# A change to a kernel

A Trainium2 kernel in raw Bass. Each change is traced through the code before it is run; then its result is given, and at the end why.

## The inputs

The reference program's inputs, by name, type and shape:

~~~text
x: float32 [4, 1024, 1024]
fside_BxSxS_0: float32 [4, 1024, 1024]
cond_512: float32 [4, 256]
L0_cond_w: float32 [1024]
L0_cond_u: float32 [1024]
L0_ffn_workspace: float32 [16, 1024]
L0_ffn_compete_w: float32 [16, 1024]
L0_ffn_compete_b: float32 [16]
L0_ffn_write_w: float32 [1024, 1024]
L0_ffn_write_b: float32 [1024]
L0_ffn_in_proj_w: float32 [3072, 1024]
L0_ffn_in_proj_b: float32 [3072]
L0_ffn_out_proj_w: float32 [1024, 1024]
L0_ffn_out_proj_b: float32 [1024]
L0_ffn_ig_w: float32 [1, 1024]
L0_ffn_ig_b: float32 [1]
L0_ffn_norm_pre_w: float32 [1024]
L0_ffn_norm_post_w: float32 [1024]
~~~

## The kernel

This version passes the check below. Parts that the changes do not touch are left out, as marked.

~~~python
import concourse.bass as bass
from concourse import mybir
from contextlib import ExitStack
fp32 = mybir.dt.float32
bf16 = mybir.dt.bfloat16
ALU = mybir.AluOpType
ACT = mybir.ActivationFunctionType
AXX = mybir.AxisListType.X
AXXY = mybir.AxisListType.XY
P = 128
B, T, C = 4, 1024, 1024
TD = 256
S, K = 16, 4
H = C // 64
NC = C // P
NT = B * NC
BS = B * S
HS = H * S
HP = H // 2
Q = 4
TQ = T // Q
EXP_MAX = 30.0
EXP_CAP = 10686474581524.463
ER_CAP = 2.0 ** 62
BIG = 3.0e38
SCALE = 0.125
def wait(eng, sem, count):
    if not (isinstance(count, int) and count <= 0):
        eng.wait_ge(sem, count)
def exists(n):
    return not isinstance(n, int) or 0 <= n < NT
def over_tiles(eng, body, lag):
    fill = 4
    for n in range(fill):
        body(n, n % 2)
    with eng.Fori(fill // 2, NT // 2 - 1) as j:
        for p in range(2):
            body(j * 2 + p, p)
    for n in range(NT - 2, NT + lag):
        body(n, n % 2)
def build(nc, xT, kT, x, cond, w_cols, u_cols, work_t, cw_cols, npre_cols, npost_cols, cb_col, wr_T, wr_b, wq, wk_T,
          wv_T, bq_cols, bk_cols, bv_cols, wo_T, wo_b, npost, out):
    with ExitStack() as ctx:
        def sb(name, shape, dt=fp32):
            return ctx.enter_context(nc.sbuf_tensor(name, shape, dt))
        def sem(name):
            return ctx.enter_context(nc.semaphore(name))
        x0T_d = nc.dram_tensor("x0T_scratch", [NT, P, T], fp32).ap()
        x1T_d = nc.dram_tensor("x1T_scratch", [NT, P, C], fp32).ap()
        A_d = nc.dram_tensor("A_scratch", [B, HP, P, NC * 32], fp32).ap()
        Bm_d = nc.dram_tensor("B_scratch", [B, 2, P, C], fp32).ap()
        sb_d = nc.dram_tensor("score_bias_scratch", [B, HP, 32], fp32).ap()
        xn_d = [nc.dram_tensor(f"x{t}_natural_scratch", [2 * B * T, C // 2], fp32).ap() for t in range(2)]
        rows_in = [[sem(f"rows_in_{t}_{k}") for k in range(K)] for t in range(2)]
        xn_out = [[sem("x0_natural_out")], [sem("x1_natural_out_even"), sem("x1_natural_out_odd")]]
        xres = sb("xres", [P, NT, NC, P])
        ident = sb("ident", [P, P])
        cwz = sb("cwz", [P, NC, 32])
        sumsq_w = sb("sumsq_w", [P, 32])
        fold = sb("fold", [P, 2, S])
        dup = sb("dup", [P, Q, 2, S])
        rows = sb("rows", [P, P])
        ones_row, head0_row = rows[0:1, :], [rows[64:65, :], rows[96:97, :]]
        tiny = sb("tiny", [P, 4])
        gain = sb("gain", [P, B, NC])
# ... lines 66 to 76 left out
        gidx = sb("gidx", [P, K], mybir.dt.uint32)
        base = sb("base", [P, 2])
        lgT = sb("lgT", [P, T])
        rstd = sb("rstd", [P, TQ])
        hstat = sb("hstat", [P, 4])
        work = sb("work", [P, 18944])
        def cut(at, n):
            return work[:, at:at + n]
        banks = [ctx.enter_context(nc.psum_tensor(f"bank{i}", [P, 2 * 512], fp32)) for i in range(4)]
        decay = sb("decay", [P, NT])
        decay2 = banks[3][:, 512:512 + NT]
        cin = sem("const_in")
        c_id = sem("const_ident")
        c_dve = sem("const_dve")
        c_act = sem("const_act")
        condb = cut(16384, B * TD)
        cwraw = cut(18432, NC * S)
        cond_sems = []
        cond_ctx = ExitStack()
        def csem(name):
            cond_sems.append(cond_ctx.enter_context(nc.semaphore(name)))
            return cond_sems[-1]
        k_in = [csem("k_in_even"), csem("k_in_odd")]
        r_in = [csem(f"r_in_{i}") for i in range(3)]
        kbuf = [cut(1024 * i, T) for i in (0, 1)]
        rbuf = [cut(1024 * i, T) for i in (2, 3, 15)]
        def constants_sp(sp):
            sp.dma_start(kbuf[0], kT[0, :, :]).then_inc(k_in[0], 16)
            sp.dma_start(condb.rearrange("p (b d) -> p b d", b=B),
                         cond.rearrange("(o b) d -> o b d", o=1).broadcast_to([P, B, TD])).then_inc(cin, 16)
            for dst, src in ((wcol[:], w_cols), (ucol[:], u_cols), (cwraw, cw_cols), (nprec[:], npre_cols), (npostc[:], npost_cols),
                             (cbcol[:], cb_col), (bqc[:], bq_cols), (bkc[:], bk_cols), (bvc[:], bv_cols)):
                sp.dma_start(dst, src).then_inc(cin, 16)
            sp.dma_start(rbuf[0], xT[0, :, :]).then_inc(r_in[0], 16)
            sp.dma_start(kbuf[1], kT[1, :, :]).then_inc(k_in[1], 16)
            for n in (1, 2):
                sp.dma_start(rbuf[n], xT[n, :, :]).then_inc(r_in[n], 16)
        def constants_pool(pool):
            nc.gpsimd.memset(ident[:], 0.0).then_inc(c_id, 1)
            nc.gpsimd.memset(fold[:], 0.0).then_inc(c_id, 1)
            nc.gpsimd.memset(ones_row, 1.0).then_inc(c_id, 1)
            pool.wait_ge(c_id, 3)
            nc.gpsimd.affine_select(out=ident[:], in_=ident[:], compare_op=ALU.not_equal, fill=1.0, base=0,
                                    pattern=[[-1, P]], channel_multiplier=1).then_inc(c_id, 1)
            for q in range(Q):
                nc.gpsimd.affine_select(out=fold[:], in_=fold[:], compare_op=ALU.not_equal, fill=1.0,
                                        base=-32 * q, pattern=[[0, 2], [-1, S]], channel_multiplier=1).then_inc(c_id, 1)
                pool.wait_ge(c_id, 5 + q)
        def constants_dve(dve):
            n = [0]
            def step(ins):
                n[0] += 1
                ins.then_inc(c_dve, 1)
                dve.wait_ge(c_dve, n[0])
            step(nc.vector.memset(tiny[:, 0:1], -1e-8))
            step(nc.vector.memset(tiny[:, 1:2], 1e-8))
            step(nc.vector.memset(tiny[:, 2:4], 1e-6))
            step(nc.vector.memset(cwz[:], 0.0))
            step(nc.vector.memset(sumsq_w[:], 1.0))
            step(nc.vector.memset(base[0:32, 1:2], 0.25))
            step(nc.vector.memset(head0_row[0], 0.0))
            step(nc.vector.memset(head0_row[0].rearrange("o (b r) -> o b r", b=B)[:, :, 0:S], 1.0))
            step(nc.vector.memset(base[32:64, 1:2], 2.0 * T + 0.25))
            dve.wait_ge(cin, 10 * 16)
            step(nc.vector.tensor_reduce(small[:, 0:4], condb.rearrange("p (b d) -> p b d", b=B), AXX, ALU.add))
            step(nc.vector.tensor_tensor(cwz[:, :, 0:S], cwraw.rearrange("p (c s) -> p c s", c=NC),
                                         nprec[:].rearrange("p (c o) -> p c o", o=1).broadcast_to([P, NC, S]),
                                         ALU.mult))
            dve.wait_ge(c_act, 3)
            step(nc.vector.tensor_scalar(small[:, 8:12], small[:, 4:8], 1.0, None, ALU.add))
            step(nc.vector.reciprocal(small[:, 12:16], small[:, 8:12]))
            step(nc.vector.tensor_scalar(small[:, 16:20], small[:, 12:16], 0.5, 0.5, ALU.mult, ALU.add))
            step(nc.vector.tensor_scalar(small[:, 20:24], small[:, 12:16], 0.2, 0.8, ALU.mult, ALU.add))
            half = small[:, 16:20].rearrange("p (b o) -> p b o", o=1).broadcast_to([P, B, NC])
            g4 = small[:, 20:24].rearrange("p (b o) -> p b o", o=1).broadcast_to([P, B, NC])
            step(nc.vector.tensor_tensor(decay[:].rearrange("p (b c) -> p b c", b=B),
                                         wcol[:].rearrange("p (b c) -> p b c", b=B), half, ALU.mult))
            step(nc.vector.tensor_tensor(decay2, decay[:], decay[:], ALU.mult))
            step(nc.vector.tensor_copy(gain[:], g4))
            step(nc.vector.memset(head0_row[1], 0.0))
            step(nc.vector.memset(head0_row[1].rearrange("o (b r) -> o b r", b=B)[:, :, 0:S], 1.0))
            step(nc.vector.memset(base[64:96, 1:2], 4.0 * T + 0.25))
            step(nc.vector.memset(base[96:P, 1:2], 6.0 * T + 0.25))
            dve.wait_ge(c_id, 4)
            quarters = ident[:].rearrange("p (q r) -> p q r", q=Q)
            step(nc.vector.tensor_reduce(base[:, 0:1], quarters[:, :, S:32], AXXY, ALU.add))
            step(nc.vector.tensor_tensor(base[:, 0:1], base[:, 0:1], base[:, 1:2], ALU.add))
            for h in range(2):
                step(nc.vector.tensor_copy(dup[:, :, h, :], quarters[:, :, 0:S]))
        def constants_act(act):
            act.wait_ge(cin, 10 * 16)
            nc.scalar.activation(wcol[:], wcol[:], ACT.Exp).then_inc(c_act, 1)
            act.wait_ge(c_act, 1)
            nc.scalar.activation(wcol[:], wcol[:], ACT.Exp, scale=-1.0).then_inc(c_act, 1)
            act.wait_ge(c_dve, 10)
            nc.scalar.activation(small[:, 4:8], small[:, 0:4], ACT.Exp, scale=-1.0).then_inc(c_act, 1)
        HT = T // 2
        ev, od = slice(0, HT), slice(HT, T)
        ek = [cut(1024 * i, T) for i in (4, 5)]
        eu = [cut(1024 * i, T) for i in (6, 7)]
        late = [xres[:, n, :, :].rearrange("p a c -> p (a c)") for n in (NT - 2, NT - 1)]
        ekv, euv = cut(8192, T), [late[0], cut(9216, T)]
        gfk, gfv = cut(10240, T), [cut(11264, T), late[1]]
        den = [cut(1024 * i, T) for i in (12, 13)]
        x0T = cut(14336, T)
        diag = [cut(18432 + P * i, P) for i in (0, 1)]
        lgacc = cut(17408, B * TQ).rearrange("p (b t) -> p b t", b=B)
        ps_num, ps_den, ps_nat = banks[0], banks[1], banks[2]
        ps_lg, ps_ss = banks[3][:, 0:TQ], banks[3][:, TQ:2 * TQ]
        x0_out = csem("x0_out")
        kc_ok, ek_ok, eu_ok = csem("kc_ok"), csem("ek_ok"), csem("eu_ok")
        er_raw, er_ok, l1_ok = csem("er_raw"), csem("er_ok"), csem("l1_ok")
        dg_ok, ekv_ok, euv_ok = csem("diag_ok"), csem("ekv_ok"), csem("euv_ok")
        prek_ok, prev_ok, gfk_ok, gfv_ok = csem("prek_ok"), csem("prev_ok"), csem("gfk_ok"), csem("gfv_ok")
        sumk_ok, den_ok, guard_ok, l2_ok = csem("sumk_ok"), csem("den_ok"), csem("guard_ok"), csem("l2_ok")
        s_ok, y_ok, euv_used, num_ok = csem("s_ok"), csem("y_ok"), csem("euv_used"), csem("num_ok")
# ... lines 193 to 195 left out
        with nc.Block() as block:
            @block.sync
            def _(sp):
                def store_natural(n):
                    b, c = n // NC, n % NC
                    wait(sp, nat_ev, n + 1)
                    rows = xn_d[0].rearrange("(b u p h) c -> b h p u c", b=B, u=NC, h=2)
                    sp.dma_start(rows[b, c // 4, :, :, c % 4 * P:c % 4 * P + P], xres[:, n, :, :])\
                        .then_inc(xn_out[0][0], 16)
                constants_sp(sp)
                for n in range(NT):
                    p = n % 2
                    if n + 2 < NT:
                        wait(sp, ekv_ok, n + 1)
                        wait(sp, euv_ok, n + 1)
                        sp.dma_start(kbuf[p], kT[n + 2, :, :]).then_inc(k_in[p], 16)
                    if n > 0 and n + 2 < NT:
                        wait(sp, s_ok, n)
                        sp.dma_start(rbuf[(n + 2) % 3], xT[n + 2, :, :]).then_inc(r_in[(n + 2) % 3], 16)
                    if n > 1:
                        store_natural(n - 2)
                    if n > 0:
                        wait(sp, x0_ok, n)
                        sp.dma_start(x0T_d[n - 1, :, :], x0T).then_inc(x0_out, 16)
                store_natural(NT - 2)
                wait(sp, x0_ok, NT)
                sp.dma_start(x0T_d[NT - 1, :, :], x0T).then_inc(x0_out, 16)
                store_natural(NT - 1)
                sp.wait_ge(x0_out, 16 * NT)
            @block.scalar
            def _(act):
                nc.scalar.preload_act_table_set("natural_log_exp_and_others")
                constants_act(act)
                for i in range(NT + 3):
                    if i < NT:
                        wait(act, k_in[i % 2], (i // 2 + 1) * 16)
                        wait(act, euv_ok, i - 1)
                        wait(act, den_ok, i - 1)
                        nc.scalar.activation(eu[i % 2], kbuf[i % 2], ACT.Exp, bias=ucol[:, i:i + 1])\
                            .then_inc(eu_ok, 1)
                        r = rbuf[i % 3]
                        wait(act, r_in[i % 3], (i // 3 + 1) * 16)
                        nc.scalar.activation(r, r, ACT.Exp, scale=-1.0).then_inc(er_raw, 1)
                    if 0 <= i - 3 < NT:
                        n = i - 3
                        wait(act, nat_ok, n + 1)
                        nc.scalar.activation(xres[:, n, :, :].rearrange("p a c -> p (a c)"), ps_nat[:, :],
                                             ACT.Copy).then_inc(nat_ev, 1)
                        if n % NC == NC - 1:
                            wait(act, lg_ok, n + 1)
                            wait(act, lg_ev, n // NC)
                            nc.scalar.activation(rstd[:], ps_ss, ACT.Ln, bias=tiny[:, 2:3], scale=1.0 / C)\
                                .then_inc(rln_ok, 1)
                            wait(act, rln_ok, n // NC + 1)
                            nc.scalar.activation(rstd[:], rstd[:], ACT.Exp, scale=-0.5).then_inc(rstd_ok, 1)
                    if 0 <= i - 2 < NT:
                        n = i - 2
                        wait(act, s_ok, n + 1)
                        nc.scalar.activation(den[n % 2], den[n % 2], ACT.Exp, scale=-1.0).then_inc(y_ok, 1)
                    if i < NT:
                        wait(act, kc_ok, i + 1)
                        nc.scalar.activation(ek[i % 2], ek[i % 2], ACT.Exp).then_inc(ek_ok, 1)
                        if i == 0:
                            act.wait_ge(c_dve, 20)
                            act.wait_ge(c_id, 4)
                        wait(act, num_ok, i - 1)
                        nc.scalar.activation(diag[i % 2], ident[:], ACT.Copy, scale=decay[:, i:i + 1])\
                            .then_inc(dg_ok, 1)
                    if 0 <= i - 1 < NT:
                        r = rbuf[(i - 1) % 3]
                        wait(act, er_ok, i)
                        nc.scalar.activation(r, r, ACT.Ln, bias=1.0).then_inc(l1_ok, 1)
                    if 0 <= i - 2 < NT:
                        n = i - 2
                        wait(act, x0_ok, n + 1)
                        nc.scalar.activation(den[n % 2], x0T, ACT.Square).then_inc(sq_ok, 1)
                    if 0 <= i - 1 < NT:
                        n = i - 1
                        d = den[n % 2]
                        wait(act, den_ok, n + 1)
                        nc.scalar.activation(d, d, ACT.Relu, bias=tiny[:, 0:1]).then_inc(guard_ok, 1)
                        wait(act, guard_ok, n + 1)
                        nc.scalar.activation(d, d, ACT.Ln, bias=tiny[:, 1:2]).then_inc(l2_ok, 1)
            @block.vector
            def _(dve):
                constants_dve(dve)
                def half(dst, src, d, done, x, y):
                    nc.vector.scalar_tensor_tensor(dst[:, x], src[:, y], d, src[:, x], ALU.mult, ALU.add)\
                        .then_inc(done, 1)
                def forward(v, d2, done):
                    nc.vector.tensor_tensor_scan(v[:, od], d2, v[:, od], 0.0, ALU.mult, ALU.add).then_inc(done, 1)
                def backward(v, d2, done):
                    back = v[:, ev][:, ::-1]
                    nc.vector.tensor_tensor_scan(back, d2, back, 0.0, ALU.mult, ALU.add).then_inc(done, 1)
                def logits(b):
                    wait(dve, rstd_ok, b + 1)
                    nc.vector.tensor_tensor(lgacc[:, b, :], ps_lg, rstd[:], ALU.mult).then_inc(lg_ev, 1)
                def product(n):
                    wait(dve, eu_ok, n + 1)
                    wait(dve, euv_used, n - 1)
                    nc.vector.scalar_tensor_tensor(euv[n % 2], eu[n % 2], EXP_CAP, kbuf[n % 2], ALU.min, ALU.mult)\
                        .then_inc(euv_ok, 1)
                product(0)
                for n in range(NT + 1):
                    p = n % 2
                    if n < NT:
                        d = decay[:, n:n + 1]
                        d2 = decay2[:, n:n + 1].broadcast_to([P, HT])
                        g = gfv[p]
                        wait(dve, ek_ok, n + 1)
                        wait(dve, sumk_ok, n)
                        half(gfk, ek[p], d, prek_ok, od, ev)
                        wait(dve, ekv_ok, n + 1)
                        wait(dve, num_ok, n - 1)
                        half(g, ekv, d, prev_ok, od, ev)
                        half(gfk, ek[p], d, prek_ok, ev, od)
                        half(g, ekv, d, prev_ok, ev, od)
                        wait(dve, prek_ok, 2 * n + 1)
                        forward(gfk, d2, gfk_ok)
                        wait(dve, prek_ok, 2 * n + 2)
                        backward(gfk, d2, gfk_ok)
                        wait(dve, prev_ok, 2 * n + 1)
                        forward(g, d2, gfv_ok)
                    if n + 1 < NT:
                        product(n + 1)
                    if n > 0:
                        wait(dve, y_ok, n)
                        wait(dve, num_ok, n)
                        wait(dve, x0_out, (n - 1) * 16)
                        wait(dve, lg_ok, n - 1)
                        wait(dve, nat_ok, n - 1)
                        scale = gain[:].rearrange("p b c -> p (b c)")[:, n - 1:n]
                        nc.vector.scalar_tensor_tensor(x0T, ps_num[:, :], scale, den[1 - p], ALU.mult, ALU.mult)\
                            .then_inc(x0_ok, 1)
                    if n < NT:
                        wait(dve, prev_ok, 2 * n + 2)
                        backward(g, d2, gfv_ok)
                        if n > NC and n % NC == 1:
                            logits(n // NC - 1)
                        wait(dve, sumk_ok, n + 1)
                        wait(dve, lg_ok, n - 1)
                        nc.vector.scalar_tensor_tensor(den[p], eu[p], EXP_CAP, ps_den[:, :], ALU.min, ALU.add)\
                            .then_inc(den_ok, 1)
                logits(B - 1)
            @block.gpsimd
            def _(pool):
                constants_pool(pool)
                for i in range(NT + 2):
                    p = i % 2
                    if i < NT:
                        wait(pool, k_in[p], (i // 2 + 1) * 16)
                        wait(pool, prek_ok, 2 * (i - 1))
                        wait(pool, ekv_ok, i - 1)
                        nc.gpsimd.tensor_scalar(ek[p], kbuf[p], EXP_MAX, None, ALU.min).then_inc(kc_ok, 1)
                    if i > 1:
                        n = i - 2
                        wait(pool, l1_ok, n + 1)
                        wait(pool, l2_ok, n + 1)
                        wait(pool, prek_ok, 2 * min(i, NT))
                        nc.gpsimd.tensor_tensor(den[n % 2], den[n % 2], rbuf[n % 3], ALU.add).then_inc(s_ok, 1)
                    if i < NT:
                        r = rbuf[i % 3]
                        wait(pool, er_raw, i + 1)
                        nc.gpsimd.tensor_scalar(r, r, ER_CAP, None, ALU.min).then_inc(er_ok, 1)
                        wait(pool, ek_ok, i + 1)
                        wait(pool, prev_ok, 2 * i)
                        nc.gpsimd.tensor_tensor(ekv, ek[p], kbuf[p], ALU.mult).then_inc(ekv_ok, 1)
            @block.tensor
            def _(pe):
                pe.wait_ge(c_id, 8)
                def add(ps, w, v, at, start):
                    n = v.shape[-1]
                    return nc.tensor.matmul(ps[:, at:at + n], w, v, start=start, stop=not start,
                                            skip_group_check=True)
                for n in range(NT + 1):
                    p = n % 2
                    if n > 0:
                        g = gfv[1 - p]
                        wait(pe, gfv_ok, 2 * n)
                        add(ps_num, ident[:], g[:, ev], 0, False)
                        add(ps_num, ident[:], g[:, od], HT, False)
                        add(ps_num, diag[1 - p], g[:, HT:T - 1], 1, False)
                        add(ps_num, diag[1 - p], g[:, 1:HT], HT, False).then_inc(num_ok, 1)
                    if n < NT:
                        wait(pe, gfk_ok, 2 * n + 2)
                        wait(pe, dg_ok, n + 1)
                        wait(pe, den_ok, n)
                        add(ps_den, ident[:], gfk[:, ev], 0, True)
                        add(ps_den, ident[:], gfk[:, od], HT, True)
                        add(ps_den, diag[p], gfk[:, HT:T - 1], 1, False)
                        add(ps_den, diag[p], gfk[:, 1:HT], HT, False).then_inc(sumk_ok, 1)
                    if n > 0:
                        wait(pe, x0_ok, n)
                        wait(pe, nat_ev, n - 1)
                        for tc in range(NC):
                            last = nc.tensor.transpose(ps_nat[:, tc * P:(tc + 1) * P], x0T[:, tc * P:(tc + 1) * P],
                                                       ident[:])
                        last.then_inc(nat_ok, 1)
                    if n < NT:
                        wait(pe, euv_ok, n + 1)
                        wait(pe, x0_ok, n)
                        add(ps_num, ident[:], euv[p][:, ev], 0, True)
                        add(ps_num, ident[:], euv[p][:, od], HT, True).then_inc(euv_used, 1)
                    if n > 0:
                        c = (n - 1) % NC
                        wait(pe, sq_ok, n)
                        if c == 0:
                            wait(pe, lg_ev, (n - 1) // NC)
                        for ps, w, v in ((ps_lg, cwz[:, c, :], x0T), (ps_ss, sumsq_w[:], den[1 - p])):
                            for q in range(Q):
                                last = nc.tensor.matmul(ps[32 * q:32 * q + 32, :], w, v[:, q * TQ:(q + 1) * TQ],
                                                        start=(c == 0 and ps is ps_lg), stop=(c == NC - 1),
                                                        skip_group_check=True)
                        last.then_inc(lg_ok, 1)
        CH = C // 2
# ... lines 411 to 422 left out
        sbias = sb("sbias", [P, 2, HS])
        bias_in = [sem("score_bias_in_0"), sem("score_bias_in_1")]
        wsT = cut(16384, NC * BS).rearrange("p (c x) -> p c x", c=NC)
        lognat = [cut(at, P).rearrange("p (b h s) -> p b h s", b=B, h=2)
# ... lines 427 to 432 left out
        def stage_sem(held, name):
            if name not in held:
                held[name] = sem(name)
            return held[name]
        def load_bias(sp, t, b):
            wait(sp, bias_in[t], 16 * b)
            sp.dma_start(sbias[:, b % 2, :], sb_d[b:b + 1, :, :].rearrange("o h r -> o (h r)").broadcast_to([P, HS]))\
                .then_inc(bias_in[t], 16)
        xTb = [cut(at, 1024).rearrange("p (c t) -> p c t", c=NC) for at in (3072, 2048)]
        xT_in = [[sem(f"xT_in_{t}_even"), sem(f"xT_in_{t}_odd")] for t in range(2)]
        def load_x(sp, t, b, tc, m, p):
            if t == 0:
                src = x0T_d[b * NC:(b + 1) * NC, :, bass.ds(tc * P, P)].rearrange("c p t -> p c t")
            else:
                src = x1T_d[m, :, :].rearrange("p (c t) -> p c t", c=NC)
            sp.dma_start(xTb[p], src).then_inc(xT_in[t][p], 16)
        b_out = [[sem(f"B_out_{t}_{i}") for i in range(4)] for t in range(2)]
        def slot_of(i):
            k = i - HP
            return (k % 2, k // 2) if k < 6 else (k % 4, 0)
        def head(t):
            def hsem(name):
                return stage_sem(head_sems, f"head_{name}")
# ... lines 456 to 470 left out
            def prod(i):
                return banks[(0, 3)[i % 2] if i < HP else (0, 3, 1, 2)[i % 4]]
            def wait_product(eng, i, copies=3):
                if i >= 0:
                    eng.wait_ge(ev_d if i % 2 else ev_a,
                                2 * (i // 2 + 1) if i < HP else HP + 3 * ((i - HP) // 2) + copies)
            def keep_warm(ps, n):
                for _ in range(n):
                    nc.tensor.matmul(ps[:, 0:512], ident[:], xres[:, 0, 0:4, :], start=True, stop=True)
            with nc.Block() as block:
                @block.sync
                def _(sp):
                    def piece(slot, w, i):
                        sp.dma_start(ring[slot], w[:, 4 * i:4 * i + 4, :]).then_inc(w_in[slot], 16)
                    piece(0, wr_T, 0)
                    if t == 0:
                        sp.wait_ge(lgt_ps, 1)
                        for h in range(2):
                            half = slice(CH * h, CH * h + CH)
                            sp.dma_start(obrow[h], wo_b[half].rearrange("(o c) -> o c", o=1)).then_inc(c_in, 16)
                            sp.dma_start(ws[64 * h:64 * h + 64, :], work_t[:, half]).then_inc(c_in, 16)
                        sp.dma_start(npb, npost.rearrange("(o c) -> o c", o=1).broadcast_to([P, C])).then_inc(c_in, 16)
                    for h in range(2):
                        sp.dma_start(wbb[64 * h:64 * h + 64, :], wr_b[CH * h:CH * h + CH]
                                     .rearrange("(o c) -> o c", o=1).broadcast_to([BS, CH])).then_inc(c_in, 16)
                    sp.wait_ge(g_in[K - 1], 16)
                    piece(1, wr_T, 1)
                    piece(2, wk_T, 0)
                    for slot, w, i, free, count in ((0, wk_T, 1, wr_ps, 1),
                                                    (1, wv_T, 0, wr_ps, 2), (2, wv_T, 1, kk_ps, 1),
                                                    (0, wq, 0, kk_ps, 2), (1, wq, 1, vv_ps, 1)):
                        sp.wait_ge(free, count)
                        piece(slot, w, i)
                    sp.wait_ge(sb_ok, 2)
                    for h in range(2):
                        sp.dma_start(sb_d[:, 4 * h:4 * h + 4, :].rearrange("(o b) h s -> o h b s", o=1),
                                     sbrow[h].rearrange("o (h b s) -> o h b s", h=4, b=B)).then_inc(st_s, 16)
                    for i in range(HP):
                        wait_product(sp, i)
                        sp.dma_start(A_d[2:B, i, :, :].rearrange("b p x -> p b x"),
                                     stageA[i % 4].rearrange("p (b x) -> p b x", b=2)).then_inc(st_a[i % 4], 16)
                        if i % 2:
                            sp.dma_start(ring[i // 4][:, i % 4 - 1:i % 4 + 1, :], wo_T[:, i - 1:i + 1, :])\
                                .then_inc(wo_in[i // 2], 16)
                    sp.wait_ge(st_s, 32)
                    load_bias(sp, t, 0)
                    for i in range(HP, 2 * HP):
                        k, r32 = (i - HP) // 4, (i - HP) % 4 * 32
                        wait_product(sp, i, 3 if slot_of(i)[1] else 1)
                        for b in range(2, B):
                            slot = slot_of(i)[0]
                            sp.dma_start(Bm_d[b, k, r32:r32 + 32, :], stageB[slot][32 * b - 64:32 * b - 32, :])\
                                .then_inc(b_out[t][slot], 16)
                        if i == HP + 3:
                            load_bias(sp, t, 1)
                            load_x(sp, t, 0, 0, 0, 0)
                    for i in range(4):
                        sp.wait_ge(st_a[i], 16 * 2)
# ... lines 529 to 543 left out
                    def project(ps, xT, i, slot, done):
                        for c in range(4 * i, 4 * i + 4):
                            for q in range(Q):
                                last = nc.tensor.matmul(
                                    ps[32 * q:32 * q + 32, :], xT[:, c, 32 * (q % 2):32 * (q % 2) + 32],
                                    ring[slot][:, c % 4, CH * (q // 2):CH * (q // 2) + CH],
                                    start=(c == 0), stop=(c == NC - 1), skip_group_check=True)
                        last.then_inc(done, 1)
                    def unfold(ps, src, done):
                        for j in range(4):
                            last = nc.tensor.transpose(ps[:, j * P:(j + 1) * P], src[:, j * P:(j + 1) * P], ident[:])
                        last.then_inc(done, 1)
# ... lines 556 to 637 left out
                @block.gpsimd
                def _(pool):
                    for s in cond_sems if t == 0 else tail_sems.values():
                        pool.sem_clear(s)
                    pool.wait_ge(idx_ok, 1)
                    for done in xn_out[t]:
                        pool.wait_ge(done, 16 * NT // len(xn_out[t]))
                    for k in range(K):
                        pool.indirect_dma_start(out=rowsG[k], out_offset=None, in_=xn_d[t],
                                                in_offset=bass.IndirectOffsetOnAxis(ap=gidx[:, k:k + 1], axis=0))\
                            .then_inc(g_in[k], 16)
                @block.scalar
                def _(act):
                    nc.scalar.preload_act_table_set("natural_log_exp_and_others")
                    if t == 0:
                        act.wait_ge(lgt_ps, 1)
                        nc.scalar.activation(lgT[:], psB[:, :], ACT.Identity, bias=cbcol[:]).then_inc(lgT_ok, 1)
                    act.wait_ge(sel_ok, 1)
                    nc.scalar.activation(top8[:, 8:12], top8[:, 0:4], ACT.Exp, bias=top8[:, 12:13],
                                         accum_out=top8[:, 13:14]).then_inc(e4_ok, 1)
                    act.wait_ge(t2_ok, 1)
                    nc.scalar.activation(nat[0], tsum, ACT.Square, accum_out=hstat[:, 0:1]).then_inc(ssq_ok, 1)
                    act.wait_ge(ss_ps, 1)
                    nc.scalar.activation(hstat[:, 1:2], psT[:, 0:1], ACT.Ln, bias=tiny[:, 2:3], scale=1.0 / C)\
                        .then_inc(ln_ok, 1)
                    act.wait_ge(ln_ok, 1)
                    nc.scalar.activation(hstat[:, 2:3], hstat[:, 1:2], ACT.Exp, scale=-0.5).then_inc(rs_ok, 1)
                    act.wait_ge(kk_ps, 2)
                    act.wait_ge(rs_ok, 1)
                    nc.scalar.activation(nat[0], psK, ACT.Copy, scale=hstat[:, 2:3]).then_inc(kn_ok, 1)
                    act.wait_ge(vv_ps, 2)
                    nc.scalar.activation(nat[1], psC, ACT.Copy, scale=hstat[:, 2:3]).then_inc(vn_ok, 1)
                    for i in range(0, 16, 2):
                        copy_product(act, lambda o, x: nc.scalar.activation(o, x, ACT.Copy), i)
                @block.vector
                def _(dve):
# ... lines 674 to 676 left out
                    dve.wait_ge(dtop, 1)
                    nc.vector.tensor_scalar(top8[:, 12:13], top8[:, 0:1], -1.0, None, ALU.mult).then_inc(sel_ok, 1)
                    nc.vector.max_index(idx8[:], top8[:, 0:8], lgT[:]).then_inc(dtop, 1)
                    dve.wait_ge(dtop, 2)
# ... lines 681 to 688 left out
                    dve.wait_ge(g_in[0], 16)
                    nc.vector.tensor_scalar(Xb, rowsG[0], top8[:, 8:9], None, ALU.mult).then_inc(xb_ok, 1)
                    for k in range(1, K):
                        dve.wait_ge(g_in[k], 16)
# ... lines 693 to 702 left out
                    nc.vector.memset(cut(8192, 2048), 0.0).then_inc(kz, 1)
                    dve.wait_ge(c_in, 16 * (7 if t == 0 else 2))
                    nc.vector.tensor_tensor(wbb, wbb, ws, ALU.add).then_inc(t1_ok, 1)
                    dve.wait_ge(wr_ps, 2)
# ... lines 707 to 709 left out
                    nc.vector.tensor_tensor(wsT.rearrange("p (h j) x -> p j h x", h=2),
                                            psC.rearrange("p (j h x) -> p j h x", j=4, h=2),
                                            npostc[:].rearrange("p (h j o) -> p j h o", h=2, o=1)
                                            .broadcast_to([P, 4, 2, BS]), ALU.mult).then_inc(wsT_ok, 1)
                    dve.wait_ge(rs_ok, 1)
                    for h in range(2):
# ... lines 716 to 745 left out
        def tail(t):
            first = t == 0
            junk = junks[t]
            def tsem(name):
                return stage_sem(tail_sems, f"tail_{name}")
# ... lines 751 to 765 left out
            def wait_Bm(eng):
                for k in range(4):
                    eng.wait_ge(b_out[t][k], 32 * (3, 3, 1, 1)[k])
# ... lines 769 to 773 left out
            def turned(m):
                return m - (NT - NC) + 1
            def tiles(eng, body, lag):
                if first:
                    for n in range(NT + lag):
                        body(n, n % 2)
                else:
                    over_tiles(eng, body, lag)
            with nc.Block() as block:
                @block.sync
                def _(sp):
                    def store(m, p):
                        if first:
                            wait(sp, x1_ok, m + 1)
                            sp.dma_start(xn_d[1].rearrange("(m p h) c -> m p (h c)", m=NT, h=2)[m, :, :], x1s[p])\
                                .then_inc(xn_out[1][p], 16)
                            wait(sp, xt_ev, m + 1)
                            sp.dma_start(x1T_d[m, :, :], x1T).then_inc(x1T_out, 16)
                        else:
                            wait(sp, fin, m + 1)
                            sp.dma_start(out[m, :, :], x1s[p]).then_inc(x1_out[p], 16)
                    def load_residual(m, p):
                        if not first:
                            wait(sp, fin, m - 1)
                            sp.dma_start(xo[p], x[m, :, :]).then_inc(xo_in[p], 16)
                    def step(b, tc, m, p):
                        if not (isinstance(m, int) and m == 0):
                            wait(sp, sc_ps, m - 1)
                            load_x(sp, t, b, tc, m, p)
                        if exists(m - 4):
                            store(m - 4, p)
                        if exists(m - 2):
                            load_residual(m - 2, p)
                    wait_Bm(sp)
                    for b in range(B):
                        if b == 0 or first:
                            for tc in range(4):
                                step(b, tc, b * NC + tc, tc % 2)
                        else:
                            with sp.Fori(0, 2) as j:
                                for p in range(2):
                                    step(b, j * 2 + p, j * 2 + (b * NC + p), p)
                        for tc in range(4, NC):
                            if 2 <= b + 1 < B:
                                i, part = (b + 1) % 2, tc % 2
                                if tc == 4:
                                    wait(sp, o_ps, NC * b)
                                    wait(sp, mat_in, 64 * (b - 1))
                                if tc < 6:
                                    sp.dma_start(Amat[:, i, 4 * part:4 * part + 4, :],
                                                 A_d[b + 1, 4 * part:4 * part + 4, :, :].rearrange("h p x -> p h x"))\
                                        .then_inc(mat_in, 16)
                                else:
                                    sp.dma_start(Bmat[part][:, i, :], Bm_d[b + 1, part, :, :]).then_inc(mat_in, 16)
                            step(b, tc, b * NC + tc, tc % 2)
                        if 2 <= b + 1 < B:
                            sp.wait_ge(mat_in, 64 * b)
                            load_bias(sp, t, b + 1)
                    for m in range(NT - 4, NT):
                        store(m, m % 2)
                        if m + 2 < NT:
                            load_residual(m + 2, m % 2)
                    if first:
                        sp.wait_ge(x1T_out, 16 * NT)
                    else:
                        for p in range(2):
                            sp.wait_ge(x1_out[p], 16 * NT // 2)
# ... lines 841 to 904 left out
                def _(dve):
                    def submax(m, p):
                        s3 = sc[p].rearrange("p (h s) -> p h s", h=H)
                        wait(dve, sc_ps, m + 1)
                        wait(dve, bias_in[t], (m // NC + 1) * 16)
                        nc.vector.tensor_tensor(sc[p], ps_s[p], sbias[:, m // NC % 2, :], ALU.add)\
                            .then_inc(bias_ok, 1)
                        wait(dve, bias_ok, m + 1)
                        nc.vector.tensor_reduce(mxp, s3, AXX, ALU.max).then_inc(mx_ok, 1)
                        wait(dve, mx_ok, m + 1)
                        nc.vector.tensor_tensor(s3, s3,
                                                mxp.rearrange("p (h o) -> p h o", o=1).broadcast_to([P, H, S]),
                                                ALU.subtract).then_inc(sub_ok, 1)
                    def body(m, p):
                        if exists(m):
                            e3 = sc[p].rearrange("p (h s) -> p h s", h=H)
                            wait(dve, e_ok, m + 1)
                            nc.vector.tensor_reduce(den16[:], e3, AXX, ALU.add).then_inc(sum_ok, 1)
                            wait(dve, sum_ok, m + 1)
                            nc.vector.reciprocal(rcp, den16[:]).then_inc(rc_ok, 1)
                            wait(dve, rc_ok, m + 1)
                            wait(dve, at_ps, m)
                            nc.vector.tensor_tensor(att.rearrange("p (h s) -> p h s", h=H), e3,
                                                    rcp.rearrange("p (h o) -> p h o", o=1)
                                                    .broadcast_to([P, H, S]), ALU.mult).then_inc(att_ok, 1)
                        if first and exists(m - 3):
                            n = m - 3
                            wait(dve, l2_ps, m - 2)
                            wait(dve, rs2_ok, m - 2)
                            nc.vector.tensor_scalar(lognat[n % NC][:, n // NC, :, :],
                                                    ps_l2.rearrange("p (h s) -> p h s", h=2),
                                                    stat2[1 - p][:, 2:3], None, ALU.mult).then_inc(l_ok, 1)
                        if exists(m - 1):
                            n = m - 1
                            wait(dve, o_ps, m)
                            wait(dve, x1_ok, m - 1)
                            nc.vector.tensor_tensor(y.rearrange("p (c x) -> p c x", c=NC),
                                                    ps_o[:, :].rearrange("p (c x) -> p c x", c=NC),
                                                    xres[:, bass.ds(n // NC * NC, NC), n % NC, :],
                                                    ALU.add).then_inc(y_ok, 1)
                        if exists(m + 1):
                            submax(m + 1, 1 - p)
                        if exists(m - 1):
                            wait(dve, rs_ok, m)
                            if not first:
                                wait(dve, x1_out[1 - p], (m - 1) // 2 * 16)
                            else:
                                wait(dve, xn_out[1][1 - p], (m - 1) // 2 * 16)
                                wait(dve, saved, m - 2)
                                wait(dve, xt_ps, m - 2)
                                wait(dve, ssq2_ok, m - 2)
                            nc.vector.scalar_tensor_tensor(x1s[1 - p], y, stat[:, 2:3], npb, ALU.mult, ALU.mult)\
                                .then_inc(x1_ok, 1)
                    submax(0, 0)
                    tiles(dve, body, 3 if first else 1)
                @block.scalar
                def _(act):
                    nc.scalar.preload_act_table_set("natural_log_exp_and_others")
                    def expo(m, p):
                        wait(act, sub_ok, m + 1)
                        nc.scalar.activation(sc[p], sc[p], ACT.Exp, scale=SCALE).then_inc(e_ok, 1)
                    def body(m, p):
                        if exists(m):
                            wait(act, at_ps, m + 1)
                            wait(act, o_ps, m)
                            nc.scalar.activation(attT, ps_at, ACT.Copy).then_inc(at_ev, 1)
                        if first and exists(m - 3) and turned(m - 3) > 0:
                            tc = (m - 3) % NC
                            wait(act, lt_ps, turned(m - 3))
                            nc.scalar.activation(lgT[:, tc * P:(tc + 1) * P], ps_lt, ACT.Identity, bias=cbcol[:])\
                                .then_inc(lt_ev, 1)
                        if exists(m - 1):
                            wait(act, y_ok, m)
                            nc.scalar.activation(junk, y, ACT.Square, accum_out=stat[:, 0:1]).then_inc(ssq_ok, 1)
                            wait(act, ssq_ok, m)
                            nc.scalar.activation(stat[:, 1:2], stat[:, 0:1], ACT.Ln, bias=tiny[:, 2:3],
                                                 scale=1.0 / C).then_inc(ln_ok, 1)
                            wait(act, ln_ok, m)
                            nc.scalar.activation(stat[:, 2:3], stat[:, 1:2], ACT.Exp, scale=-0.5).then_inc(rs_ok, 1)
                        if exists(m + 1):
                            expo(m + 1, 1 - p)
                        if first and exists(m - 2):
                            wait(act, l_ps, m - 1)
                            nc.scalar.activation(lp, ps_l, ACT.Copy).then_inc(lp_ok, 1)
                        if first and exists(m - 1):
                            q = stat2[1 - p]
                            wait(act, x1_ok, m)
                            wait(act, l_ok, m - 2)
                            nc.scalar.activation(junk, x1s[1 - p], ACT.Square, accum_out=q[:, 0:1])\
                                .then_inc(ssq2_ok, 1)
                            wait(act, ssq2_ok, m)
                            nc.scalar.activation(q[:, 1:2], q[:, 0:1], ACT.Ln, bias=tiny[:, 2:3],
                                                 scale=1.0 / C).then_inc(ln2_ok, 1)
                            wait(act, ln2_ok, m)
                            nc.scalar.activation(q[:, 2:3], q[:, 1:2], ACT.Exp, scale=-0.5).then_inc(rs2_ok, 1)
                            wait(act, xt_ps, m)
                            wait(act, l_ps, m - 1)
                            wait(act, x1T_out, (m - 1) * 16)
                            nc.scalar.activation(x1T, ps_x[:, :], ACT.Copy).then_inc(xt_ev, 1)
                    expo(0, 0)
                    if first:
                        wait_Bm(act)
                    tiles(act, body, 3 if first else 1)
                if first:
                    @block.gpsimd
                    def _(pool):
                        for s in head_sems.values():
                            pool.sem_clear(s)
                        def body(m, p):
                            wait(pool, x1_ok, m + 1)
                            nc.gpsimd.tensor_copy(xres[:, bass.ds(m // NC * NC, NC), m % NC, :],
                                                  x1s[p].rearrange("p (c x) -> p c x", c=NC)).then_inc(saved, 1)
                        tiles(pool, body, 0)
                else:
                    @block.gpsimd
                    def _(pool):
                        def body(m, p):
                            wait(pool, x1_ok, m + 1)
                            wait(pool, xo_in[p], (m // 2 + 1) * 16)
                            nc.gpsimd.tensor_tensor(x1s[p], x1s[p], xo[p], ALU.add).then_inc(fin, 1)
                        over_tiles(pool, body, 0)
        stat2 = [sb("stat_even", [P, 4]), sb("stat_odd", [P, 4])]
# ... lines 1027 to 1031 left out
def kernel(**inputs):
# ... lines 1033 to 1036 left out
    def cols(v, rep=1):
        return np.tile(v.reshape(-1, P).T, (1, rep))
    def chunked(w):
        return w.reshape(-1, P, w.shape[1]).transpose(1, 0, 2)
# ... lines 1041 to 1043 left out
    arrays = {
# ... lines 1045 to 1050 left out
        "workspace": np.tile(i["L0_ffn_workspace"], (B, 1)),
# ... lines 1052 to 1054 left out
        "cb_col": np.tile(i["L0_ffn_compete_b"], 2 * B).reshape(P, 1),
# ... lines 1056 to 1069 left out
    for name, a in arrays.items():
        a = np.ascontiguousarray(a)
        fed[f"in_{name}"] = a
        args.append(nc.dram_tensor(f"in_{name}", a.shape, mybir.dt.from_np(a.dtype), kind="ExternalInput").ap())
    args.append(nc.dram_tensor("out_0", [NT, P, C], fp32, kind="ExternalOutput").ap())
# ... lines 1075 to 1078 left out
~~~

## The check

Each version is built for the chip and then run in the instruction-level simulator with its race detector on. The run must end, and the outputs must be finite and agree with the reference within bounds. A version can fail by a data race, a semaphore race, a deadlock, NaN or inf, wrong values, a read of memory that it has not written, or a refusal by the build. The simulator fills memory that was never written with NaN and refuses most reads of bytes that still belong to an earlier tile.

## Change 1, to the kernel above

~~~diff
--- before.py
+++ after.py
@@ -89,6 +89,7 @@
         c_id = sem("const_ident")
         c_dve = sem("const_dve")
         c_act = sem("const_act")
+        hc_row, hc_base, hc_dup = sem("head_const_row"), sem("head_const_base"), sem("head_const_dup")
         condb = cut(16384, B * TD)
         cwraw = cut(18432, NC * S)
         cond_sems = []
@@ -133,10 +134,6 @@
             step(nc.vector.memset(tiny[:, 2:4], 1e-6))
             step(nc.vector.memset(cwz[:], 0.0))
             step(nc.vector.memset(sumsq_w[:], 1.0))
-            step(nc.vector.memset(base[0:32, 1:2], 0.25))
-            step(nc.vector.memset(head0_row[0], 0.0))
-            step(nc.vector.memset(head0_row[0].rearrange("o (b r) -> o b r", b=B)[:, :, 0:S], 1.0))
-            step(nc.vector.memset(base[32:64, 1:2], 2.0 * T + 0.25))
             dve.wait_ge(cin, 10 * 16)
             step(nc.vector.tensor_reduce(small[:, 0:4], condb.rearrange("p (b d) -> p b d", b=B), AXX, ALU.add))
             step(nc.vector.tensor_tensor(cwz[:, :, 0:S], cwraw.rearrange("p (c s) -> p c s", c=NC),
@@ -153,22 +150,29 @@
                                          wcol[:].rearrange("p (b c) -> p b c", b=B), half, ALU.mult))
             step(nc.vector.tensor_tensor(decay2, decay[:], decay[:], ALU.mult))
             step(nc.vector.tensor_copy(gain[:], g4))
-            step(nc.vector.memset(head0_row[1], 0.0))
-            step(nc.vector.memset(head0_row[1].rearrange("o (b r) -> o b r", b=B)[:, :, 0:S], 1.0))
-            step(nc.vector.memset(base[64:96, 1:2], 4.0 * T + 0.25))
-            step(nc.vector.memset(base[96:P, 1:2], 6.0 * T + 0.25))
+        def head_constants_dve(dve):
             dve.wait_ge(c_id, 4)
+            for h in range(2):
+                nc.vector.memset(head0_row[h], 0.0).then_inc(hc_row, 1)
+            dve.wait_ge(hc_row, 2)
+            for h in range(2):
+                nc.vector.memset(head0_row[h].rearrange("o (b r) -> o b r", b=B)[:, :, 0:S], 1.0).then_inc(hc_dup, 1)
+            for q in range(B):
+                nc.vector.memset(base[32 * q:32 * q + 32, 1:2], 2.0 * T * q + 0.25).then_inc(hc_base, 1)
             quarters = ident[:].rearrange("p (q r) -> p q r", q=Q)
-            step(nc.vector.tensor_reduce(base[:, 0:1], quarters[:, :, S:32], AXXY, ALU.add))
-            step(nc.vector.tensor_tensor(base[:, 0:1], base[:, 0:1], base[:, 1:2], ALU.add))
+            nc.vector.tensor_reduce(base[:, 0:1], quarters[:, :, S:32], AXXY, ALU.add).then_inc(hc_base, 1)
+            dve.wait_ge(hc_base, B + 1)
+            nc.vector.tensor_tensor(base[:, 0:1], base[:, 0:1], base[:, 1:2], ALU.add).then_inc(hc_dup, 1)
             for h in range(2):
-                step(nc.vector.tensor_copy(dup[:, :, h, :], quarters[:, :, 0:S]))
+                nc.vector.tensor_copy(dup[:, :, h, :], quarters[:, :, 0:S]).then_inc(hc_dup, 1)
         def constants_act(act):
             act.wait_ge(cin, 10 * 16)
             nc.scalar.activation(wcol[:], wcol[:], ACT.Exp).then_inc(c_act, 1)
             act.wait_ge(c_act, 1)
             nc.scalar.activation(wcol[:], wcol[:], ACT.Exp, scale=-1.0).then_inc(c_act, 1)
-            act.wait_ge(c_dve, 10)
+            act.wait_ge(kc_ok, 1)
+            nc.scalar.activation(ek[0], ek[0], ACT.Exp).then_inc(ek_ok, 1)
+            act.wait_ge(c_dve, 6)
             nc.scalar.activation(small[:, 4:8], small[:, 0:4], ACT.Exp, scale=-1.0).then_inc(c_act, 1)
         HT = T // 2
         ev, od = slice(0, HT), slice(HT, T)
@@ -253,10 +257,11 @@
                         wait(act, s_ok, n + 1)
                         nc.scalar.activation(den[n % 2], den[n % 2], ACT.Exp, scale=-1.0).then_inc(y_ok, 1)
                     if i < NT:
-                        wait(act, kc_ok, i + 1)
-                        nc.scalar.activation(ek[i % 2], ek[i % 2], ACT.Exp).then_inc(ek_ok, 1)
-                        if i == 0:
-                            act.wait_ge(c_dve, 20)
+                        if i > 0:
+                            wait(act, kc_ok, i + 1)
+                            nc.scalar.activation(ek[i % 2], ek[i % 2], ACT.Exp).then_inc(ek_ok, 1)
+                        else:
+                            act.wait_ge(c_dve, 12)
                             act.wait_ge(c_id, 4)
                         wait(act, num_ok, i - 1)
                         nc.scalar.activation(diag[i % 2], ident[:], ACT.Copy, scale=decay[:, i:i + 1])\
@@ -295,7 +300,6 @@
                     wait(dve, euv_used, n - 1)
                     nc.vector.scalar_tensor_tensor(euv[n % 2], eu[n % 2], EXP_CAP, kbuf[n % 2], ALU.min, ALU.mult)\
                         .then_inc(euv_ok, 1)
-                product(0)
                 for n in range(NT + 1):
                     p = n % 2
                     if n < NT:
@@ -310,6 +314,8 @@
                         half(g, ekv, d, prev_ok, od, ev)
                         half(gfk, ek[p], d, prek_ok, ev, od)
                         half(g, ekv, d, prev_ok, ev, od)
+                        if n == 0:
+                            product(0)
                         wait(dve, prek_ok, 2 * n + 1)
                         forward(gfk, d2, gfk_ok)
                         wait(dve, prek_ok, 2 * n + 2)
@@ -318,6 +324,8 @@
                         forward(g, d2, gfv_ok)
                     if n + 1 < NT:
                         product(n + 1)
+                    if n == NT:
+                        head_constants_dve(dve)
                     if n > 0:
                         wait(dve, y_ok, n)
                         wait(dve, num_ok, n)
@@ -340,13 +348,27 @@
             @block.gpsimd
             def _(pool):
                 constants_pool(pool)
-                for i in range(NT + 2):
+                def cap_k(i, p):
+                    wait(pool, k_in[p], (i // 2 + 1) * 16)
+                    wait(pool, prek_ok, 2 * (i - 1))
+                    wait(pool, ekv_ok, i - 1)
+                    nc.gpsimd.tensor_scalar(ek[p], kbuf[p], EXP_MAX, None, ALU.min).then_inc(kc_ok, 1)
+                def cap_r(i, p):
+                    r = rbuf[i % 3]
+                    wait(pool, er_raw, i + 1)
+                    nc.gpsimd.tensor_scalar(r, r, ER_CAP, None, ALU.min).then_inc(er_ok, 1)
+                def product_k(i, p):
+                    wait(pool, ek_ok, i + 1)
+                    wait(pool, prev_ok, 2 * i)
+                    nc.gpsimd.tensor_tensor(ekv, ek[p], kbuf[p], ALU.mult).then_inc(ekv_ok, 1)
+                cap_k(0, 0)
+                product_k(0, 0)
+                cap_k(1, 1)
+                cap_r(0, 0)
+                for i in range(1, NT + 2):
                     p = i % 2
-                    if i < NT:
-                        wait(pool, k_in[p], (i // 2 + 1) * 16)
-                        wait(pool, prek_ok, 2 * (i - 1))
-                        wait(pool, ekv_ok, i - 1)
-                        nc.gpsimd.tensor_scalar(ek[p], kbuf[p], EXP_MAX, None, ALU.min).then_inc(kc_ok, 1)
+                    if 1 < i < NT:
+                        cap_k(i, p)
                     if i > 1:
                         n = i - 2
                         wait(pool, l1_ok, n + 1)
@@ -354,12 +376,8 @@
                         wait(pool, prek_ok, 2 * min(i, NT))
                         nc.gpsimd.tensor_tensor(den[n % 2], den[n % 2], rbuf[n % 3], ALU.add).then_inc(s_ok, 1)
                     if i < NT:
-                        r = rbuf[i % 3]
-                        wait(pool, er_raw, i + 1)
-                        nc.gpsimd.tensor_scalar(r, r, ER_CAP, None, ALU.min).then_inc(er_ok, 1)
-                        wait(pool, ek_ok, i + 1)
-                        wait(pool, prev_ok, 2 * i)
-                        nc.gpsimd.tensor_tensor(ekv, ek[p], kbuf[p], ALU.mult).then_inc(ekv_ok, 1)
+                        cap_r(i, p)
+                        product_k(i, p)
             @block.tensor
             def _(pe):
                 pe.wait_ge(c_id, 8)
~~~

### Trace

1. Hunks in order.
   - Three new persistent semaphores: `hc_row`, `hc_base`, `hc_dup`.
   - `constants_dve` loses four early memsets (`base`, `head0_row[0]`), four later ones, and the `base`/`dup` tail with its `c_id` wait.
   - New `head_constants_dve` writes `head0_row`, `base`, `dup`.
   - `constants_act` gains `wait kc_ok 1` and the Exp of `ek[0]`; its `c_dve` threshold goes 10 to 6.
   - The ACT loop skips that Exp at i=0; its threshold goes 20 to 12.
   - DVE moves `product(0)` behind the four `half` calls of n=0 and calls `head_constants_dve` at n=NT.
   - Pool is split into `cap_k`, `cap_r`, `product_k`, with trip 0 peeled and `cap_k(1,1)` moved before `cap_r(0,0)`.

2. Do the new `c_dve` thresholds name the right steps? Counting `step` calls: `tiny` 1, 2, 3; `cwz` 4; `sumsq_w` 5; `tensor_reduce` into `small[:, 0:4]` 6; `cwz` product 7; `small[:, 8:12]` 8; reciprocal 9; `small[:, 16:20]` 10; `small[:, 20:24]` 11; `decay` 12; `decay2` 13; `gain` 14. ACT's wait for 6 covers its read of `small[:, 0:4]`. Its wait for 12 covers `scale=decay[:, i:i + 1]`. Each step waits for itself, so counts map one to one onto steps.

3. ACT formerly waited for 20, which covered more than `decay`. What else did that protect? `diag[0]` occupies work 18432 to 18559, the same columns as `cwraw` (NC*S = 128). The reader of `cwraw` is step 7, below 12, so the first diag write follows it. ACT reads `tiny` (steps 1 to 3) as bias only from i=1. ACT reads neither `decay2` nor `gain`; DVE waits for both before leaving `constants_dve`. Nothing is exposed here.

4. Does the early Exp form a cycle? ACT needs `kc_ok` 1. Pool supplies it from `cap_k(0, 0)`, after `constants_pool` (its own `c_id` only) and `k_in[0]` 16, the first SP transfer; `prek_ok` -2 and `ekv_ok` -1 are skipped by `wait`. ACT raises `ek_ok` to 1, then waits for `c_dve` 6. DVE reaches step 6 after `cin` 160, with no dependence on ACT. DVE then waits for `c_act` 3 before step 8, and ACT supplies it. No edge runs back to Pool's constants, so the chain ends.

5. Pool's first trips by hand.
   - `product_k(0, 0)`: `ek_ok` 1, `prev_ok` 0 skipped; writes `ekv`, `ekv_ok` 1.
   - `cap_k(1, 1)`: `k_in[1]` 16, other waits at 0; writes `ek[1]`, `kc_ok` 2. SP issues `kT[1]` unconditionally in `constants_sp`.
   - `cap_r(0, 0)`: `er_raw` 1, from ACT's i=0 body, which up to that increment waits only on transfers and satisfied counts.
   - i=1: `1 < i` is false, so no second `cap_k(1)`; `cap_r(1)` wants `er_raw` 2, `product_k(1)` wants `ek_ok` 2 and `prev_ok` 2.
   ACT at i=1 issues eu, then the r Exp (`er_raw` 2), then the ek Exp after `kc_ok` 2. Then it waits for `er_ok` 1, already queued on Pool. DVE raises `prev_ok` to 2 at n=0. No deadlock.

6. Can `kc_ok` 1 be met by the wrong increment? The second `cap_k` is issued only after `ek_ok` 1, which follows ACT's wait on `kc_ok` 1. The second increment therefore cannot precede that wait.

7. Middle and last Pool trips. At i=16, `cap_k(16, 0)` wants `k_in[0]` 144, `prek_ok` 30, `ekv_ok` 15; then the den add for n=14; then `cap_r`, `product_k` with `prev_ok` 32. These are the removed lines' conditions in their order. At i=32 and 33 only the den add runs, with `prek_ok` 64. Each tile is capped once: 0 and 1 peeled, 2 to 31 in the loop.

8. `product(0)` now follows four `half` calls. Could its late `euv_ok` close a cycle or free `kbuf[0]` early? The halves need `ek_ok` 1 and `ekv_ok` 1, both independent of `euv_ok`. `product(0)` then needs `eu_ok` 1, which ACT issues at i=0 right after its constants. SP refills `kbuf[0]` only after `ekv_ok` 1 and `euv_ok` 1, so the read is protected. ACT at i=1 waits `euv_ok` 0; at i=2 it waits 1, which arrives. PE needs `euv_ok` 1 only after its first `ps_den` group. Order of `euv_ok` increments remains product 0, 1, 2.

9. Inside `head_constants_dve`. Two zero memsets on rows 64 and 96, wait `hc_row` 2 (both), then the 1.0 memsets over the same rows: ordered. Four `base` memsets for partitions 32q of column 1 give 0.25, 2048.25, 4096.25, 6144.25, matching the removed 2T, 4T, 6T constants. The reduce writes column 0 only, so it is disjoint from them. `hc_base` 5 collects all five increments before the in-place add. `dup` copies read only `ident`, behind `c_id` 4. Both inputs of the add start at partition 0, hence one quadrant.

10. Does anything in the first block read `base`, `dup` or `head0_row`, now written only at n=32? Its printed SP, ACT, DVE, Pool and PE bodies name none of them. The readers come in `head`, in another `nc.Block()`.

11. `hc_dup` reaches 5 and no printed line waits for it. Are the final writes ordered with the head's readers? The new writes are not the last DVE work: the final `x0T` product (`x0_ok` 32) follows and is consumed by PE, ACT and SP, and VectorE's queue is strict FIFO, as the Trainium skill states on PSUM. FIFO alone does not prove landing, since the skill's VectorE page calls the drain no visibility fence. A stronger sign is in the code: Pool opens the head with `pool.sem_clear(s)` over `cond_sems` with no wait at all, though the other engines use those counts up to the end of the first block. That is sound only if leaving a Block synchronises the engines. The readers' own waits are partly left out. This suspicion is not fully closed by a quoted wait, but the block boundary answers it.

12. Name scope: `constants_act` refers to `kc_ok`, `ek` and `ek_ok`, which are assigned in `build` before the block runs it. Three more semaphores are small against the 256 on the core, of which some are reserved, though the total cannot be formed from the printed lines.

13. Weighing: counts agree, no cycle appears, and values are preserved. The riskiest new access is the head's read of `base`, `dup` and `head0_row` without an `hc_dup` wait; the Block boundary that also makes the unguarded `pool.sem_clear(s)` sound closes it. The forecast is a pass, with a data race there as the remaining risk.

Verdict before the run: it passes the check (chance of passing: 83 in 100).

### Result

The version passed the check. It also gave the right result on a Trainium2 chip.

## Why change 1 passed

A near version deadlocked:

~~~text
DeadlockException: Deadlock detected!
simulate(): machine quiescent with 17 timeline(s) still parked — deadlock:
  core 0 I-1090: parked on SemWait { wait: SyncWait { sync_type: semaphore, id: 114, ant_name: Some("const_act"), wait_mode: sem_ge_imm, wait_value: Some(3), wait_reg: None }, receive_overhead_ns: 7 }
  core 0 I-2045: parked on SemWait { wait: SyncWait { sync_type: semaphore, id: 127, ant_name: Some("er_raw"), wait_mode: sem_ge_imm, wait_value: Some(1), wait_reg: None }, receive_overhead_ns: 35 }
[cut]
~~~

From that version to this one:

~~~diff
--- before.py
+++ after.py
@@ -173,5 +173,5 @@
             act.wait_ge(kc_ok, 1)
             nc.scalar.activation(ek[0], ek[0], ACT.Exp).then_inc(ek_ok, 1)
-            act.wait_ge(c_dve, 8)
+            act.wait_ge(c_dve, 6)
             nc.scalar.activation(small[:, 4:8], small[:, 0:4], ACT.Exp, scale=-1.0).then_inc(c_act, 1)
         HT = T // 2
@@ -262,5 +262,5 @@
                             nc.scalar.activation(ek[i % 2], ek[i % 2], ACT.Exp).then_inc(ek_ok, 1)
                         else:
-                            act.wait_ge(c_dve, 14)
+                            act.wait_ge(c_dve, 12)
                             act.wait_ge(c_id, 4)
                         wait(act, num_ok, i - 1)
~~~

The place most easily broken is the handshake between `constants_act` and `constants_dve`. ACT must raise `c_act` to 3 with its Exp of `small[:, 0:4]`, and DVE stops at `dve.wait_ge(c_act, 3)` before its eighth step. With four memsets removed, only seven steps stand before that wait: `tiny` three times, `cwz`, `sumsq_w`, the reduce (6) and the `cwz` product (7). `act.wait_ge(c_dve, 6)` names the reduce that writes `small[:, 0:4]`, so it can be met.

The near version had `act.wait_ge(c_dve, 8)`. DVE halts at 7 awaiting `c_act` 3, and ACT awaits 8: a cycle. The message shows a timeline parked on `const_act` for 3, which is DVE's wait. The one parked on `er_raw` for 1 is likely Pool's `cap_r(0, 0)`, since ACT never reaches its i=0 body.

The second line, `act.wait_ge(c_dve, 12)`, names the `decay` step. Its former 14 was the last step, `gain`, so it was reachable once the first cycle is gone; that single correction was not run. The rule comes from the code: a threshold must not exceed what the other engine can post before it waits back for a count that is raised only behind this wait.

The trace in hindsight. The forecast was right. Steps 2 and 4 decided it: the recount puts the reduce at 6 and `decay` at 12, and DVE reaches 6 without ACT.

The counts and values of step 9 recount correctly, as do those of steps 5 and 7. 

Step 11 rests on inference: `hc_dup` reaches 5 (two row memsets, one add, two copies) with no printed wait, and some head readers are left out. The pass settles that doubt for the simulator; the chip run gave the right result, which does not by itself prove the ordering. Step 13 ranked this above the `c_dve` handshake, where the near version actually failed.

To carry over. When steps are removed from a counted sequence in which two engines wait on each other, recount each threshold and check that the producer can post it before its own wait for anything that the consumer posts only behind that threshold.
